# Graph neural network over edges: softmax, GCN, gated and PNA aggregation layers

A Trainium2 kernel in raw Bass, and a series of changes to it. Each change is traced through the code, then its result is given.

The kernel makes seven passes over 200000 edges, held as two overlapping halves of 196 blocks of 512 edges, in 49 trips of four blocks. In the six gathering passes GpSimd fetches node rows by index and the Tensor engine turns them into columns in PSUM. The Vector engine then runs segmented scans over those columns (in STAT, statistics), and the Scalar engine evaluates functions and copies PSUM out. Each `Ring` holds four semaphores, one per block of a trip, and `done` turns pass, trip, block and distance back into the count to wait for. Between passes the Tensor engine runs node products through the two banks of `pm`, which the Vector engine hands back through `s_po`.

## The inputs

The reference program's inputs, by name, type and shape:

~~~text
x: float32 [6250, 64]
src: int32 [200000]
dst: int32 [200000]
edge_attr_128: float32 [200000, 128]
edge_attr_16: float32 [200000, 16]
edge_attr_64: float32 [200000, 64]
L0_gnn_W: float32 [64, 64]
L0_gnn_b: float32 [64]
L1_gnn_W1: float32 [64, 64]
L1_gnn_b1: float32 [64]
L1_gnn_W2: float32 [64, 64]
L1_gnn_b2: float32 [64]
L2_gnn_fc_w: float32 [128, 256]
L2_gnn_fc_b: float32 [128]
L2_gnn_bn1_w: float32 [128]
L2_gnn_bn1_b: float32 [128]
L2_gnn_bn2_w: float32 [64]
L2_gnn_bn2_b: float32 [64]
L3_gnn_We: float32 [2, 16, 64]
L3_gnn_be: float32 [2, 64]
L3_gnn_Wpre: float32 [2, 128, 64]
L3_gnn_bpre: float32 [2, 64]
L3_gnn_Wpost: float32 [2, 448, 64]
L3_gnn_bpost: float32 [2, 64]
L3_gnn_Wlin: float32 [2, 64, 64]
L3_gnn_blin: float32 [2, 64]
L3_gnn_gamma: float32 [2, 64]
L3_gnn_beta: float32 [2, 64]
~~~

## The kernel

This version passes the check below. Parts that the changes do not touch are left out, as marked.

~~~python
import concourse.bass as bass
from concourse import mybir
from contextlib import ExitStack
N, E, F = 6250, 200000, 64
P = 128
NT = -(-N // P)
NP = NT * P
LAST = N - (NT - 1) * P
J = 4
BLK = P * J
U = 4
NB = -(-(-(-(E // 2) // BLK)) // U) * U
H = NB * BLK
IT = NB // U
BASE1 = E - H
OVER = H - BASE1
BIG = 3e38
SOFT, GCN1, GCN2, STAT, MSG, PNA1, PNA2 = range(7)
GATHER = (SOFT, GCN1, GCN2, STAT, PNA1, PNA2)
SCANS = (SOFT, GCN1, GCN2, MSG, PNA1, PNA2)
PNA = (PNA1, PNA2)
UNITS = {SOFT: 3, GCN1: 1, GCN2: 1, MSG: 1, PNA1: 3, PNA2: 3}
GS = 4
GROUPS = [(a, min(a + GS, NT)) for a in range(0, NT, GS)]
NG = len(GROUPS)
class Ring:
    def __init__(self, sem, name, adds):
        self.sems = [sem(f"{name}{u}") for u in range(U)]
        self.adds, self.base, total = adds, {}, 0
        for p in range(7):
            self.base[p] = total
            total += adds.get(p, 0) * IT
    def done(self, engine, p, i, u, back=0):
        own = u >= back
        value = i * self.adds[p] + (self.base[p] + self.adds[p] * own)
        if not (isinstance(value, int) and value <= 0):
            engine.wait_ge(self.sems[u - back if own else u - back + U], value)
    def all_done(self, engine, p):
        for u in range(U):
            engine.wait_ge(self.sems[u], self.base[p] + IT * self.adds[p])
def gnn_kernel(nc, x, src, dst, ea128, ea16, ea64, W0, b0, W1, b1, W2, b2, fcw, fcb, bn1w, bn1b,
               bn2w, bn2b, We, be, Wpre, bpre, Wpost, bpost, Wlin, blin, gamma, beta, out):
    f32, bf16, i32, u16 = mybir.dt.float32, mybir.dt.bfloat16, mybir.dt.int32, mybir.dt.uint16
    ALU, ACT, AX = mybir.AluOpType, mybir.ActivationFunctionType, mybir.AxisListType
    dram = lambda name, shape, dt=f32: nc.dram_tensor(name, shape, dt, kind="Internal").ap()
    keep_d = dram("keep_d", (2, H), bf16)
# ... lines 47 to 51 left out
    with ctx:
        sb = lambda name, shape, dt=f32: ctx.enter_context(nc.sbuf_tensor(name, shape, dt))
        pb = lambda name, shape, dt=f32: ctx.enter_context(nc.psum_tensor(name, shape, dt))
        sem = lambda name: ctx.enter_context(nc.semaphore(name))
# ... lines 56 to 104 left out
        B = {n: sb("B" + n, [P, k * F]) for n, k in (
# ... lines 106 to 121 left out
        s_col = ring("s_col", one(GATHER))
        s_tev = ring("s_tev", one((STAT,)))
        s_cus = ring("s_cus", one(GATHER))
        s_hot = ring("s_hot", one((SOFT,)))
        s_hus = ring("s_hus", one((SOFT,)))
# ... lines 127 to 138 left out
        s_lk = ring("s_lk", {SOFT: 3, MSG: 3, **one((GCN1, GCN2, STAT, *PNA), 0)})
        s_c, s_ld, s_w, s_wp, s_wc, s_wd = (sem(n) for n in ("s_c", "s_ld", "s_w", "s_wp", "s_wc", "s_wd"))
        s_kw, s_kd, s_dve, s_pre, s_zero = (sem(n) for n in ("s_kw", "s_kd", "s_dve", "s_pre", "s_zero"))
        s_h, s_cum, s_cnt, s_end, s_endg, s_r0, s_free = (sem(n) for n in (
            "s_h", "s_cum", "s_cnt", "s_end", "s_endg", "s_r0", "s_free"))
        s_oh, s_ohm = sem("s_oh"), sem("s_ohm")
        s_a2s, s_a2d = sem("s_a2s"), sem("s_a2d")
        s_p2s, s_p2d = sem("s_p2s"), sem("s_p2d")
        s_in, s_tr, s_tc, s_mm, s_po = (sem(n) for n in ("s_in", "s_tr", "s_tc", "s_mm", "s_po"))
        s_tb, s_td, s_fin, s_t1, s_bn = (sem(n) for n in ("s_tb", "s_td", "s_fin", "s_t1", "s_bn"))
        s_go = sem("s_go")
        block = ctx.enter_context(nc.Block())
        def feats(w, c):
            return feat[:, w, c * P:(c + 1) * P]
        ENDS = (SOFT, GCN1, GCN2, MSG, PNA1, PNA2)
        CALLS = [
            (lambda w, c: tmp[:, w, :], F, 1, lambda c: w0T[:, :], F),
            (lambda w, c: xres[:, w, :], F, 1, lambda c: w1s[:, :], F),
            (lambda w, c: tmp[:, w, :], F, 1, lambda c: w2s[:, :], F),
            (lambda w, c: xres[:, w, :], F, 1, lambda c: wsT[:, :], 2 * F),
# ... lines 159 to 164 left out
        STEPS = [(k, g, c) for k, call in enumerate(CALLS) for g in range(NG) for c in range(call[2])]
        first_step = {k: next(n for n, s in enumerate(STEPS) if s[0] == k) for k in range(len(CALLS))}
        calls_before = {SOFT: 0, GCN1: 2, GCN2: 3, STAT: 5, MSG: 5, PNA1: 6, PNA2: 8}
        LOADED = 16 * (4 + 2 * 10 + 6 + 4 + 8 + 2)
        TABLE = {GCN1: 16, GCN2: 32, STAT: 64, PNA1: 80, PNA2: 96}
        SKIP = OVER % BLK
        assert OVER // BLK == 1
        wide = feat[:, :, :].rearrange("p w c -> p (w c)").bitcast(i32)
        EW = 2 * H // P
# ... lines 174 to 179 left out
        def _(sp):
            nload = 0
            def load(o, i):
                nonlocal nload
                sp.dma_start(o, i).then_inc(s_ld, 16)
                nload += 1
# ... lines 186 to 232 left out
            sp.wait_ge(s_kd, 32)
            def attr_load(p, i, u):
                if p not in (SOFT, STAT, MSG, *PNA):
                    return
                (s_abs if p == MSG else s_col).done(sp, p, i, u, back=2)
                b = blk(i, u)
                for h, e0 in ((0, 0), (1, BASE1)):
                    rows = bass.ds(b * BLK + e0, BLK)
                    if p == SOFT:
                        to = attr[:, u % 2, 0:2 * J * F].rearrange("p (j h c) -> p j h c", j=J, h=2)[:, :, h, :]
                        of = ea64[rows, :].rearrange("(p j) c -> p j c", j=J)
                    elif p == STAT:
                        to = attr[:, u % 2, h * J * P:(h + 1) * J * P]
                        of = ea128[rows, :].rearrange("(p j) c -> p (j c)", j=J)
                    elif p in PNA:
                        to = attr[:, u % 2, h * F:h * F + F]
                        of = ea16[rows, :].rearrange("(p j) c -> p (j c)", j=J)
                    if p == MSG:
                        for part in range(2):
                            sp.dma_start(attr[h * F:h * F + F, u % 2, part * BLK:(part + 1) * BLK],
                                         total_d[bass.ds(b, 1), part * F:part * F + F, h, :]
                                         .rearrange("a c n -> (a c) n")).then_inc(s_att.sems[u], 16)
                    else:
                        sp.dma_start(to, of).then_inc(s_att.sems[u], 16)
            def mask_load(p, i, u):
                if p not in SCANS or u % 2:
                    return
                s_res.done(sp, p, i, u, back=U - 1)
                for h in range(2):
                    sp.dma_start(keep[h * F:h * F + F, u // 2, :],
                                 keep_d[h:h + 1, bass.ds(blk(i, u) * BLK, 2 * BLK)].broadcast_to([F, 2 * BLK]))\
                      .then_inc(s_kee.sems[u], 16)
            ntab = 0
            for p in range(7):
                if p == MSG:
                    s_out.all_done(sp, STAT)
                for u in range(U):
                    mask_load(p, 0, u)
                    attr_load(p, 0, u)
                with sp.Fori(1, IT) as i:
                    for u in range(U):
                        mask_load(p, i, u)
                        attr_load(p, i, u)
                if p == STAT:
                    s_out.all_done(sp, STAT)
                    sp.dma_start(eT[:, 0, 0:BLK - SKIP], total_d[OVER // BLK, :, 1, SKIP:BLK]).then_inc(s_t1, 16)
                    continue
                s_out.all_done(sp, p)
                r, k = (runs3_d, 3) if UNITS[p] == 3 else (runs1_d, 1)
                if p > 0:
                    sp.wait_ge(s_free, ENDS.index(p))
# ... lines 284 to 298 left out
        def _(g):
# ... lines 300 to 303 left out
            g.memset(valid[:, :], 1.0).then_inc(s_c, 1)
            g.iota(iota[:, :], pattern=[[1, P]], base=0, channel_multiplier=0,
                   allow_small_or_imprecise_dtypes=True).then_inc(s_c, 1)
            g.wait_ge(s_c, 6)
            g.affine_select(out=ident[:, :], in_=ident[:, :], compare_op=ALU.is_equal, fill=0.0, base=0,
                            pattern=[[-1, P]], channel_multiplier=1).then_inc(s_c, 1)
            g.affine_select(out=tri[:, :], in_=tri[:, :], compare_op=ALU.is_ge, fill=0.0, base=0,
                            pattern=[[1, P]], channel_multiplier=-1).then_inc(s_c, 1)
            g.affine_select(out=valid[:, :], in_=valid[:, :], compare_op=ALU.is_ge, fill=0.0, base=LAST - 1,
                            pattern=[[0, 1]], channel_multiplier=-1).then_inc(s_c, 1)
            def rows(p, i, u):
                s_idx.done(g, p, i, u)
                s_col.done(g, p, i, u, back=U)
                g.sem_inc(s_go, 1)
                tables = {SOFT: [x], GCN1: [table_d[0]], GCN2: [table_d[1]], STAT: [tsrc_d, tdst_d],
                          PNA1: [table_d[2]], PNA2: [table_d[3]]}[p]
                for n, table in enumerate(tables):
                    for h in range(2):
                        for j in range(J):
                            to = gat[:, u, n, j, h, :] if p == STAT else \
                                gat1[:, u, (j * 2 + h) * F:(j * 2 + h + 1) * F]
                            idx = (idx_src, idx_dst)[n][:, u, h * J + j:h * J + j + 1]
                            g.indirect_dma_start(out=to, out_offset=None, in_=table,
                                                 in_offset=bass.IndirectOffsetOnAxis(ap=idx, axis=0))\
                             .then_inc(s_gat.sems[u], 16)
            nend = 0
            for p in range(7):
                if p != MSG:
                    if p != SOFT:
                        g.wait_ge(s_td, TABLE[p])
                    for u in range(U):
                        rows(p, 0, u)
                    with g.Fori(1, IT) as i:
                        for u in range(U):
                            rows(p, i, u)
                if p == STAT:
                    continue
                g.wait_ge(s_end, 1)
                s_out.all_done(g, p)
                if p > 0:
                    g.wait_ge(s_free, ENDS.index(p))
                r, k = (runs3_d, 3) if UNITS[p] == 3 else (runs1_d, 1)
                for w in range(NT):
                    g.indirect_dma_start(out=feat[:, w, F:F + k * F], out_offset=None, in_=r,
# ... lines 348 to 350 left out
        def _(pe):
            mm = nc.tensor.matmul
            pe.wait_ge(s_c, 9)
            pe.wait_ge(s_ld, LOADED)
            def tp(o, i, k):
                return nc.tensor.transpose(o, i, ident[0:k, 0:k])
            pe.wait_ge(s_wp, 1)
            tp(pm[0:F, 0, 0:F], wraw0[:, :], F)
            tp(pm[0:F, 0, F:F + P], fcraw[:, 0:F], P)
            tp(pm[0:F, 0, F + P:F + 2 * P], fcraw[:, F:2 * F], P)
            for l in range(2):
                tp(pm[0:F, 0, 2 * P + F + 16 * l:2 * P + F + 16 * l + 16], weS[:, l, :], 16)
# ... lines 363 to 366 left out
            last.then_inc(s_w, 1)
            pe.wait_ge(s_wp, 2)
            for l in range(2):
                for c in range(4):
                    mm(pe_[:, l, c * F:(c + 1) * F], wpostT[:, l, c, :], wlin[:, l, :], start=True, stop=True)
                mm(pe_[:, l, 4 * F:5 * F], vecb[:, l, 1, :], wlin[:, l, :], start=True, stop=True)
                mm(pe_[:, l, 5 * F:6 * F], vecb[:, l, 0, :], wbot[:, l, :], start=True, stop=True)
                last = mm(pe_[0:16, l, 6 * F:7 * F], weST[:, l, :], wbot[:, l, :], start=True, stop=True)
            last.then_inc(s_w, 1)
            pe.wait_ge(s_wc, 1)
            pe.wait_ge(s_wd, 16 * 16)
            def turn_features(p, i, u):
                if p not in (STAT, *PNA):
                    return
                s_att.done(pe, p, i, u)
                s_eC.done(pe, p, i, u, back=1)
                if p == STAT:
                    for h in range(2):
                        for j in range(J):
                            last = nc.tensor.transpose(pe_[:, h, j:BLK:J], attr[:, u % 2, (h * J + j) * P:(h * J + j + 1) * P], ident[:, :])
                else:
                    last = nc.tensor.transpose(pe_[:, 0, 0:P], attr[:, u % 2, 0:P], ident[:, :])
                last.then_inc(s_eT.sems[u], 1)
            def columns(p, i, u):
                if p == MSG:
                    return
                s = u % 2
                s_gat.done(pe, p, i, u)
                if p != STAT:
                    s_cus.done(pe, p, i, u, back=2)
                if p == SOFT:
                    s_att.done(pe, p, i, u)
                if p == STAT:
                    s_tev.done(pe, p, i, u, back=2)
                if p in (STAT, *PNA):
                    s_eC.done(pe, p, i, u)
                if p == STAT:
                    for h in range(2):
                        to = (pm[:, h, :], pt[:, 1 + h, :])[s]
                        mm(to, weT[:, :], eT[:, s, h * BLK:(h + 1) * BLK], start=True, stop=False, skip_group_check=True)
                        for j in range(J):
                            for n in range(2):
                                last = mm(to[:, j:BLK:J], gat[:, u, n, j, h, :], ident[:, :],
                                          start=False, stop=(n == 1), skip_group_check=True)
                else:
                    for j in range(J):
                        to = pm[:, s, j:BLK:J]
                        if p == SOFT:
                            mm(to, attr[:, u % 2, j * P:(j + 1) * P], ident[:, :], start=True, stop=False, skip_group_check=True)
                        if p in PNA:
                            mm(to, wblk[:, PNA.index(p), j, :], eT[:, s, 0:P], start=True, stop=False, skip_group_check=True)
                        last = mm(to, gat1[:, u, j * P:(j + 1) * P], ident[:, :],
                                  start=(p in (GCN1, GCN2)), stop=True, skip_group_check=True)
                last.then_inc(s_col.sems[u], 1)
            def turn_back(p, i, u):
                if p == SOFT:
                    s_hot.done(pe, p, i, u)
                    for n in range(2 * J):
                        last = mm(ph[:, 0:NT], hot_lo[:, u % 2, n, :], hot_hi[:, u % 2, n, :],
                                  start=False, stop=False, skip_group_check=True)
                    last.then_inc(s_hus.sems[u], 1)
                if p == STAT:
                    return
                s_res.done(pe, p, i, u)
                s_rev.done(pe, p, i, u, back=1)
                for k in range(UNITS[p]):
                    for j in range(J):
                        last = nc.tensor.transpose(pt[:, k, j * P:(j + 1) * P], res[:, u % 2, k, 1 + j:1 + BLK:J], ident[:, :])
                last.then_inc(s_row.sems[u], 1)
            small = 0
            def small_product(n, o, w, v):
                pe.wait_ge(s_p2s, n)
                mm(o, w, v, start=True, stop=True).then_inc(s_p2d, 1)
            def node_matmuls(calls):
                steps = [n for n, s in enumerate(STEPS) if s[0] in calls]
                def turn(n):
                    k, gr, c = STEPS[n]
                    rows_, width = CALLS[k][0], CALLS[k][1]
                    if n == first_step[k]:
                        pe.wait_ge(s_in, k + 1)
                    if n >= 2:
                        pe.wait_ge(s_tc, n - 1)
                    a, z = GROUPS[gr]
                    for w in range(a, z):
                        last = nc.tensor.transpose(pe_[0:width, n % 2, (w - a) * P:(w - a + 1) * P], rows_(w, c), ident[:, :])
                    last.then_inc(s_tr, 1)
                def product(n):
                    k, gr, c = STEPS[n]
                    _, width, chunks, weight, cols = CALLS[k]
                    G = k * NG + gr
                    pe.wait_ge(s_tc, n + 1)
                    if c == 0 and G >= 2:
                        pe.wait_ge(s_po, G - 1)
                    a, z = GROUPS[gr]
                    for w in range(a, z):
                        last = mm(pm[:, G % 2, (w - a) * cols:(w - a + 1) * cols], aT[0:width, n % 2, (w - a) * P:(w - a + 1) * P],
                                  weight(c), start=(c == 0 and w == a), stop=(c == chunks - 1), skip_group_check=True)
                    last.then_inc(s_mm, 1)
                turn(steps[0])
                for n in steps:
                    if n + 1 <= steps[-1] and STEPS[n + 1][0] == STEPS[n][0]:
                        turn(n + 1)
                        product(n)
                    else:
                        product(n)
                        if n + 1 <= steps[-1]:
                            turn(n + 1)
            for p in range(7):
                if p == SOFT:
                    pe.wait_ge(s_wc, 2)
                    mm(ph[:, 0:NT], hot_lo[:, 1, 0, :], hot_hi[:, 1, 0, :], start=True, stop=False, skip_group_check=True).then_inc(s_h, 1)
                if p != SOFT:
                    pe.wait_ge(s_po, calls_before[p] * NG)
                turn_features(p, 0, 0)
                columns(p, 0, 0)
                turn_features(p, 0, 1)
                def body(i, end):
                    for u in range(U):
                        nxt, nx2 = (i + (u + 1) // U, (u + 1) % U), (i + (u + 2) // U, (u + 2) % U)
                        if not (end and u + 1 >= U):
                            columns(p, *nxt)
                        if not (end and u + 2 >= U):
                            turn_features(p, *nx2)
                        turn_back(p, i, u)
                body(0, False)
                with pe.Fori(1, IT - 1) as i:
                    body(i, False)
                body(IT - 1, True)
                if p == SOFT:
                    pe.wait_ge(s_zero, 2)
                    mm(ph[:, 0:NT], hot_lo[:, 0, 0, :], hot_hi[:, 0, 0, :], start=False, stop=True, skip_group_check=True).then_inc(s_h, 1)
                    pe.wait_ge(s_cnt, 1)
                    mm(ph[:, 64:64 + NT], tri[:, :], cnt[:, :], start=True, stop=True)
                    mm(ph[:, 128:128 + NT], ones[:, :], cnt[:, :], start=True, stop=True).then_inc(s_cum, 1)
                    for w in range(NT):
                        pe.wait_ge(s_oh, w + 1)
                        mm(ph[:, 256:256 + NT], hot_lo[:, w % 2, 0, :], hot_hi[:, w % 2, 0, :],
                           start=(w == 0), stop=(w == NT - 1), skip_group_check=True).then_inc(s_ohm, 1)
                    small_product(1, ph[:, 384:385], ones[:, :], col1[:, 0:1])
                    node_matmuls([0])
# ... lines 507 to 512 left out
                elif p == STAT:
                    pe.wait_ge(s_p2s, 2)
                    for h in range(2):
                        for part in range(2):
# ... lines 517 to 533 left out
        def _(act):
            A = nc.scalar.activation
            def masks(p, i, u):
                if p not in (SOFT, *PNA) or u % 2:
                    return
                v = u // 2
                s_kee.done(act, p, i, u)
                s_res.done(act, p, i, u, back=U - 1)
                if p in PNA:
                    A(pos[:, v, :], keep[:, v, :], ACT.Copy, scale=-BIG, bias=BIG)
                A(neg[:, v, :], keep[:, v, :], ACT.Copy, scale=BIG, bias=-BIG).then_inc(s_neg.sems[u], 1)
# ... lines 545 to 558 left out
            def features(p, i, u):
                s_eT.done(act, p, i, u)
                s_col.done(act, p, i, u, back=2)
                s = u % 2
                if p == STAT:
                    A(eT[:, s, :], pe_[:, :, :].rearrange("p h n -> p (h n)"), ACT.Copy).then_inc(s_eC.sems[u], 1)
                else:
                    A(eT[:, s, 0:P], pe_[:, 0, 0:P], ACT.Copy).then_inc(s_eC.sems[u], 1)
            def scaled_gate(i, u):
                s_att.done(act, MSG, i, u)
                s_res.done(act, MSG, i, u, back=2)
                A(dif[:, u % 2, 0:BLK], attr[:, u % 2, 0:BLK], ACT.Identity, scale=bnsc[:, 0:1], bias=bnbi[:, 0:1])\
                    .then_inc(s_zg.sems[u], 1)
            def logs(i, u):
                s_abs.done(act, MSG, i, u)
                A(expd[:, u % 2, :], expd[:, u % 2, :], ACT.Exp).then_inc(s_e1.sems[u], 1)
                s_e1.done(act, MSG, i, u)
                A(expd[:, u % 2, :], expd[:, u % 2, :], ACT.Ln, bias=1.0).then_inc(s_ln.sems[u], 1)
            def body(p, i, end):
                for u in range(U):
                    nxt, nx2 = (i + (u + 1) // U, (u + 1) % U), (i + (u + 2) // U, (u + 2) % U)
                    if p in (STAT, *PNA) and not (end and u + 2 >= U):
                        features(p, *nx2)
                    masks(p, i, u)
                    s = u % 2
                    if p == SOFT:
                        s_dif.done(act, p, i, u)
                        A(expd[:, s, :], dif[:, s, :], ACT.Exp).then_inc(s_exp.sems[u], 1)
                    if p == STAT:
                        s_col.done(act, p, i, u)
                        s_out.done(act, p, i, u, back=2)
                        s_cus.done(act, p, i, u, back=2)
                        for h in range(2):
                            last = A(expd[:, s, h * BLK:(h + 1) * BLK], (pm[:, h, :], pt[:, 1 + h, :])[s], ACT.Copy)
                        last.then_inc(s_tev.sems[u], 1)
                        s_tev.done(act, p, i, u)
                        act.dma_start(total_d[bass.ds(blk(i, u), 1), :, :, :].rearrange("a p h n -> (a p) (h n)"),
                                      expd[:, s, :]).then_inc(s_out.sems[u], 16)
                        continue
                    if p == MSG:
                        if not (end and u + 1 >= U):
                            scaled_gate(*nxt)
                            logs(*nxt)
                        s_sp.done(act, p, i, u)
                        A(dif[:, s, 0:BLK], dif[:, s, 0:BLK], ACT.Exp).then_inc(s_sg.sems[u], 1)
                    rows_out(p, i, u)
            def node_copies(calls):
                for n, (k, gr, c) in enumerate(STEPS):
                    if k not in calls:
                        continue
                    act.wait_ge(s_tr, n + 1)
                    if n >= 2:
                        act.wait_ge(s_mm, n - 1)
                    width, cols = CALLS[k][1], (GROUPS[gr][1] - GROUPS[gr][0]) * P
                    A(aT[0:width, n % 2, 0:cols], pe_[0:width, n % 2, 0:cols], ACT.Copy).then_inc(s_tc, 1)
            asked = 0
            def small(o, i, f, **kw):
                nonlocal asked
                asked += 1
                act.wait_ge(s_a2s, asked)
                A(o, i, f, **kw).then_inc(s_a2d, 1)
            act.wait_ge(s_wc, 1)
            for p in range(7):
                if p in (STAT, *PNA):
                    features(p, 0, 0)
                    features(p, 0, 1)
                if p == MSG:
                    small(col1[:, 2:4], col1[:, 0:2], ACT.Sqrt)
                    act.wait_ge(s_wc, 3)
                    scaled_gate(0, 0)
                    logs(0, 0)
                body(p, 0, False)
                with act.Fori(1, IT - 1) as i:
                    body(p, i, False)
                body(p, IT - 1, True)
                if p == SOFT:
                    small(dinv[:, :], mu[:, :], ACT.Sqrt)
                    small(amp[:, :], mu[:, :], ACT.Ln)
                    small(mu[:, :], var[:, :], ACT.Ln, bias=1.0)
                    small(tmp[:, :, :], tmp[:, :, :], ACT.Exp)
                    small(tmp2[:, :, :], tmp2[:, :, :], ACT.Exp)
                    node_copies([0])
# ... lines 641 to 662 left out
        def _(dve):
            V = nc.vector
            TT, TS, STT, SCAN = V.tensor_tensor, V.tensor_scalar, V.scalar_tensor_tensor, V.tensor_tensor_scan
            chain = 0
            def link(ins):
                nonlocal chain
                chain += 1
                ins.then_inc(s_dve, 1)
                dve.wait_ge(s_dve, chain)
            asked = [0, 0]
            def ask_scalar():
                asked[0] += 1
                dve.sem_inc(s_a2s, 1)
                dve.wait_ge(s_a2d, asked[0])
            def ask_tensor():
                asked[1] += 1
                dve.sem_inc(s_p2s, 1)
                dve.wait_ge(s_p2d, asked[1])
# ... lines 681 to 694 left out
            def copy_indices(p, i, u, new):
                b = new
                last = TS(idx_src[:, u, :].rearrange("p (h j) -> p h j", h=2), src_all[:, :, bass.ds(b, 1), :].rearrange("p h a j -> p h (a j)"), 0.0, None, ALU.add)
                if p == STAT:
                    last = TS(idx_dst[:, u, :].rearrange("p (h j) -> p h j", h=2), dst_all[:, :, bass.ds(b, 1), :].rearrange("p h a j -> p h (a j)"), 0.0, None, ALU.add)
                last.then_inc(s_idx.sems[u], 1)
# ... lines 701 to 730 left out
            for s in range(2):
                link(V.memset(hot_lo[:, s, 0, :], 0.0))
                link(V.memset(hot_hi[:, s, 0, :], 0.0))
            dve.sem_inc(s_wc, 1)
            dve.wait_ge(s_h, 1)
            def scan(p, u, k, mask, data, mul=False, low=False):
                s = u % 2
                return SCAN(res[:, s, k, 1:BLK + 1], mask, data, res[:, 1 - s, k, BLK:BLK + 1],
                            ALU.mult if mul else ALU.add, ALU.add if mul else ALU.min if low else ALU.max)
            def scaled(i, u):
                s = u % 2
                s_att.done(dve, MSG, i, u)
                TS(dif[:, s, BLK:], attr[:, u % 2, BLK:2 * BLK], bnsc[:, 1:2], bnbi[:, 1:2], ALU.mult, ALU.add)\
                    .then_inc(s_lk.sems[u], 1)
                dve.wait_ge(s_lk.sems[u], i * s_lk.adds[MSG] + (s_lk.base[MSG] + 1))
                s_zg.done(dve, MSG, i, u)
                STT(expd[:, s, :], dif[:, s, :], -1.0, dif[:, s, :], ALU.mult, ALU.min).then_inc(s_abs.sems[u], 1)
            def step(p, i, u, end):
                s, v, half = u % 2, u // 2, slice((u % 2) * BLK, (u % 2) * BLK + BLK)
                nlink = 0 if p != MSG else 1
                def chained(ins):
                    nonlocal nlink
                    nlink += 1
                    ins.then_inc(s_lk.sems[u], 1)
                    dve.wait_ge(s_lk.sems[u], i * s_lk.adds[p] + (s_lk.base[p] + nlink))
                if p in GATHER:
                    (s_tev if p == STAT else s_col).done(dve, p, i, u)
                    if not end:
                        copy_indices(p, i, u, i * U + (u + U))
                if p in SCANS:
                    s_row.done(dve, p, i, u, back=2)
                    s_res.done(dve, p, i, u, back=1)
                if p in (SOFT, *PNA):
                    s_neg.done(dve, p, i, u - u % 2)
                elif p in SCANS:
                    s_kee.done(dve, p, i, u - u % 2)
                col = pm[:, s, :]
                if p in (GCN1, GCN2):
                    last = scan(p, u, 0, keep[:, v, half], col, mul=True)
                    last.then_inc(s_res.sems[u], 1)
                    s_res.done(dve, p, i, u)
                    dve.sem_inc(s_cus.sems[u], 1)
                elif p in PNA:
                    scan(p, u, 0, keep[:, v, half], col, mul=True)
                    scan(p, u, 1, pos[:, v, half], col, low=True)
                    scan(p, u, 2, neg[:, v, half], col).then_inc(s_res.sems[u], 1)
                    s_res.done(dve, p, i, u)
                    dve.sem_inc(s_cus.sems[u], 1)
                elif p == SOFT:
                    V.tensor_copy(res[:, s, 0, 0:1], res[:, 1 - s, 0, BLK:BLK + 1])
                    chained(scan(p, u, 0, neg[:, v, half], col))
                    R = res[:, s, 0, 1:BLK + 1]
                    chained(TT(dif[:, s, 0:BLK], res[:, s, 0, 0:BLK], neg[:, v, half], ALU.add))
                    TT(dif[:, s, BLK:], col, R, ALU.subtract)
                    TT(dif[:, s, 0:BLK], dif[:, s, 0:BLK], R, ALU.subtract).then_inc(s_dif.sems[u], 1)
                    s_hus.done(dve, p, i, u, back=2)
                    for hot, part, n in ((hot_lo, dlo, P), (hot_hi, dhi, NT)):
                        last = TT(hot[:, s, :, :].rearrange("p (h j) c -> p h j c", h=2),
# ... lines 789 to 791 left out
                    s_exp.done(dve, p, i, u)
                    chained(TT(mex[:, :], col, expd[:, s, BLK:], ALU.mult))
                    dve.sem_inc(s_cus.sems[u], 1)
                    scan(p, u, 1, expd[:, s, 0:BLK], expd[:, s, BLK:], mul=True)
                    scan(p, u, 2, expd[:, s, 0:BLK], mex[:, :], mul=True).then_inc(s_res.sems[u], 1)
                    s_res.done(dve, p, i, u)
                elif p == STAT:
                    for h in range(2):
                        last = V.bn_stats(stats[:, bass.ds(i * U + (u + h * NB), 1), :].rearrange("p a k -> p (a k)"),
                                          expd[:, s, h * BLK:(h + 1) * BLK])
                    last.then_inc(s_cus.sems[u], 1)
                elif p == MSG:
                    if not (end and u + 1 >= U):
                        scaled(i + (u + 1) // U, (u + 1) % U)
                    s_ln.done(dve, p, i, u)
                    STT(dif[:, s, 0:BLK], dif[:, s, 0:BLK], 0.0, expd[:, s, 0:BLK], ALU.min, ALU.subtract).then_inc(s_sp.sems[u], 1)
                    chained(STT(mex[:, :], dif[:, s, BLK:], 0.0, expd[:, s, BLK:], ALU.max, ALU.add))
                    s_sg.done(dve, p, i, u)
                    chained(TT(mex[:, :], mex[:, :], dif[:, s, 0:BLK], ALU.mult))
                    scan(p, u, 0, keep[:, v, half], mex[:, :], mul=True).then_inc(s_res.sems[u], 1)
            def edge_pass(p):
                if p in SCANS:
                    link(V.memset(res[:, 1, :, BLK:BLK + 1], 0.0))
                if p in GATHER and p != SOFT:
                    for u in range(U):
                        copy_indices(p, 0, u, u)
                if p == MSG:
                    scaled(0, 0)
                for u in range(U):
                    step(p, 0, u, False)
                with dve.Fori(1, IT - 1) as i:
                    for u in range(U):
                        step(p, i, u, False)
                for u in range(U):
                    step(p, IT - 1, u, True)
            over_f = lambda a: a.unsqueeze(2).broadcast_to([P, NT, F])
            over_w = lambda a, n=NT: a.unsqueeze(1).broadcast_to([P, n, F])
            by_f = lambda a: a.rearrange("p w c -> p c w")
            part = lambda k: feat[:, :, k * F:(k + 1) * F]
            def keep_valid(a):
                link(TS(a[:, NT - 1, :], a[:, NT - 1, :], valid[:, 0:1], None, ALU.mult))
            def layer_norm(a, t, o):
                link(V.reduce_sum(mu[:, :], a, axis=AX.X))
                link(TS(mu[:, :], mu[:, :], 1.0 / F, None, ALU.mult))
                link(TT(a, a, over_f(mu[:, :]), ALU.subtract))
                link(TT(t, a, a, ALU.mult))
                link(V.reduce_sum(var[:, :], t, axis=AX.X))
                link(TS(var[:, :], var[:, :], 1.0 / F, 1e-5, ALU.mult, ALU.add))
                ask_scalar()
                link(V.reciprocal(var[:, :], var[:, :]))
                link(TT(o, a, over_f(var[:, :]), ALU.mult))
# ... lines 843 to 858 left out
            def node_call(k, post):
                dve.sem_inc(s_in, 1)
                cols = CALLS[k][4]
                nstep = [n for n, s in enumerate(STEPS) if s[0] == k]
                for g, (a, z) in enumerate(GROUPS):
                    last = nstep[0] + (g + 1) * CALLS[k][2]
                    dve.wait_ge(s_mm, last)
                    G = k * NG + g
                    post(a, z, pm[:, G % 2, 0:(z - a) * cols].rearrange("p (n c) -> p n c", c=cols)).then_inc(s_po, 1)
                dve.wait_ge(s_po, (k + 1) * NG)
            def ends(p):
                n = ENDS.index(p) + 1
                dve.wait_ge(s_endg, n * NT * 16)
                dve.wait_ge(s_r0, n * 16)
            def whole_sum(k):
                link(TT(tmp[:, :, :], over_w(row0[:, 0:F]), over_f(flag[:, :]), ALU.mult))
                link(TT(part(k), part(k), tmp[:, :, :], ALU.add))
                link(TT(part(k), part(k), over_f(full[:, :]), ALU.mult))
            def table_free(p):
                if p in TABLE:
                    dve.wait_ge(s_td, TABLE[p])
            def counts():
                dve.wait_ge(s_hus.sems[U - 1], s_hus.base[SOFT] + IT)
                link(V.memset(hot_lo[:, 0, 0, :], 0.0))
                link(V.memset(hot_hi[:, 0, 0, :], 0.0))
# ... lines 884 to 929 left out
            def extreme(k, op, sign):
                link(TS(mu[:, :], flag[:, :], 1.0, sign * BIG, ALU.subtract, ALU.mult))
                link(TT(tmp[:, :, :], over_w(row0[:, (k - 1) * F:k * F]), over_f(flag[:, :]), ALU.mult))
                link(TT(tmp[:, :, :], tmp[:, :, :], over_f(mu[:, :]), ALU.add))
            T, T2 = tmp[:, :, :], tmp2[:, :, :]
            X, TAB = xres[:, :, :], tab[:, :, :]
# ... lines 936 to 1025 left out
                def post(a, z, o):
                    link(TT(tmp[:, a:z, :], o[:, :, F:2 * F], amp[:, a:z].unsqueeze(2).broadcast_to([P, z - a, F]), ALU.mult))
                    return TT(tmp[:, a:z, :], tmp[:, a:z, :], o[:, :, 0:F], ALU.add)
# ... lines 1029 to 1041 left out
_INS = ["x", "src", "dst", "edge_attr_128", "edge_attr_16", "edge_attr_64", "L0_gnn_W", "L0_gnn_b",
# ... lines 1043 to 1046 left out
def kernel(**inputs):
# ... lines 1048 to 1053 left out
    for name in _INS:
        a = _np.ascontiguousarray(inputs[name])
        arrays[f"in_{name}_dram"] = a
        args.append(nc.dram_tensor(f"in_{name}_dram", a.shape, _mybir.dt.from_np(a.dtype), kind="ExternalInput").ap())
    args.append(nc.dram_tensor("out_0_dram", (6250, 64), _mybir.dt.float32, kind="ExternalOutput").ap())
# ... lines 1059 to 1062 left out
~~~

## The check

Each version is built for the chip and then run in the instruction-level simulator with its race detector on. The run must end, and the outputs must be finite and agree with the reference within bounds. A version can fail by a data race (a PSUM bank conflict among them), a semaphore race, a deadlock, NaN or inf, wrong values, a read of memory that it has not written, or a refusal by the build. The simulator fills memory that was never written with NaN and refuses most reads of bytes that still belong to an earlier tile.

## Change 1, to the kernel above

~~~diff
--- before.py
+++ after.py
@@ -475,8 +475,7 @@
                 if p == SOFT:
                     pe.wait_ge(s_wc, 2)
                     mm(ph[:, 0:NT], hot_lo[:, 1, 0, :], hot_hi[:, 1, 0, :], start=True, stop=False, skip_group_check=True).then_inc(s_h, 1)
-                if p != SOFT:
-                    pe.wait_ge(s_po, calls_before[p] * NG)
+                pe.wait_ge(s_po, calls_before[p] * NG)
                 turn_features(p, 0, 0)
                 columns(p, 0, 0)
                 turn_features(p, 0, 1)
@@ -488,8 +487,7 @@
                         if not (end and u + 2 >= U):
                             turn_features(p, *nx2)
                         turn_back(p, i, u)
-                body(0, False)
-                with pe.Fori(1, IT - 1) as i:
+                with pe.Fori(0, IT - 1) as i:
                     body(i, False)
                 body(IT - 1, True)
                 if p == SOFT:
~~~

The change makes the Tensor engine wait on `s_po` in every pass, with a count of zero in SOFT, and moves its first `body` iteration into the hardware loop. Two things are to be checked: whether the `back` waits in `columns`, `turn_features` and `turn_back` ask at `i` = 0 only for counts already reachable, and whether `pe.wait_ge(s_po, 0)` builds and passes before any `node_call`.

`Ring.done` computes `value = i * self.adds[p] + (self.base[p] + self.adds[p] * own)`, and `base[p]` sums 49 trips of every earlier pass. `s_cus` rises by one per block, so its base is 0 in SOFT, 49 in GCN1, 98 in GCN2 and 196 in PNA1, which is what each of its four semaphores holds once the earlier passes have ended. A `back` wait that reaches into the previous trip asks at `i` = 0 for `base[p]`, whether that zero is literal or held by the loop. The loop form differs in one way: `value` is no Python integer, so a wait for 0 is issued instead of skipped. `Fori(0, IT - 1)` runs trips 0 to 47 and `body(IT - 1, True)` runs 48, so the instruction order stays.

`calls_before[SOFT]` is 0, so the new wait is for 0 on `s_po`. `node_call` raises `s_po` with `.then_inc(s_po, 1)`, and its first call follows SOFT's edges. The test is "at least", and a count of 0 meets it. The number is a plain constant like GCN1's 26, so it builds and passes.

Verdict: it passes the check.

Result: the version passed the check.

## Change 2, on top of change 1

~~~diff
--- before.py
+++ after.py
@@ -31,10 +31,10 @@
             self.base[p] = total
             total += adds.get(p, 0) * IT
     def done(self, engine, p, i, u, back=0):
-        own = u >= back
-        value = i * self.adds[p] + (self.base[p] + self.adds[p] * own)
-        if not (isinstance(value, int) and value <= 0):
-            engine.wait_ge(self.sems[u - back if own else u - back + U], value)
+        if u >= back:
+            engine.wait_ge(self.sems[u - back], i * self.adds[p] + (self.base[p] + self.adds[p]))
+        else:
+            engine.wait_ge(self.sems[u - back + U], i * self.adds[p] + self.base[p])
     def all_done(self, engine, p):
         for u in range(U):
             engine.wait_ge(self.sems[u], self.base[p] + IT * self.adds[p])
@@ -266,10 +266,7 @@
             for p in range(7):
                 if p == MSG:
                     s_out.all_done(sp, STAT)
-                for u in range(U):
-                    mask_load(p, 0, u)
-                    attr_load(p, 0, u)
-                with sp.Fori(1, IT) as i:
+                with sp.Fori(0, IT) as i:
                     for u in range(U):
                         mask_load(p, i, u)
                         attr_load(p, i, u)
@@ -331,9 +328,7 @@
                 if p != MSG:
                     if p != SOFT:
                         g.wait_ge(s_td, TABLE[p])
-                    for u in range(U):
-                        rows(p, 0, u)
-                    with g.Fori(1, IT) as i:
+                    with g.Fori(0, IT) as i:
                         for u in range(U):
                             rows(p, i, u)
                 if p == STAT:
@@ -392,8 +387,7 @@
                     return
                 s = u % 2
                 s_gat.done(pe, p, i, u)
-                if p != STAT:
-                    s_cus.done(pe, p, i, u, back=2)
+                s_cus.done(pe, p, i, u, back=2)
                 if p == SOFT:
                     s_att.done(pe, p, i, u)
                 if p == STAT:
@@ -460,7 +454,7 @@
                     a, z = GROUPS[gr]
                     for w in range(a, z):
                         last = mm(pm[:, G % 2, (w - a) * cols:(w - a + 1) * cols], aT[0:width, n % 2, (w - a) * P:(w - a + 1) * P],
-                                  weight(c), start=(c == 0 and w == a), stop=(c == chunks - 1), skip_group_check=True)
+                                  weight(c), start=(c == 0), stop=(c == chunks - 1), skip_group_check=True)
                     last.then_inc(s_mm, 1)
                 turn(steps[0])
                 for n in steps:
@@ -585,7 +579,6 @@
                     if p == STAT:
                         s_col.done(act, p, i, u)
                         s_out.done(act, p, i, u, back=2)
-                        s_cus.done(act, p, i, u, back=2)
                         for h in range(2):
                             last = A(expd[:, s, h * BLK:(h + 1) * BLK], (pm[:, h, :], pt[:, 1 + h, :])[s], ACT.Copy)
                         last.then_inc(s_tev.sems[u], 1)
@@ -625,8 +618,7 @@
                     act.wait_ge(s_wc, 3)
                     scaled_gate(0, 0)
                     logs(0, 0)
-                body(p, 0, False)
-                with act.Fori(1, IT - 1) as i:
+                with act.Fori(0, IT - 1) as i:
                     body(p, i, False)
                 body(p, IT - 1, True)
                 if p == SOFT:
@@ -752,7 +744,7 @@
                     ins.then_inc(s_lk.sems[u], 1)
                     dve.wait_ge(s_lk.sems[u], i * s_lk.adds[p] + (s_lk.base[p] + nlink))
                 if p in GATHER:
-                    (s_tev if p == STAT else s_col).done(dve, p, i, u)
+                    s_col.done(dve, p, i, u)
                     if not end:
                         copy_indices(p, i, u, i * U + (u + U))
                 if p in SCANS:
@@ -796,7 +788,7 @@
                 elif p == STAT:
                     for h in range(2):
                         last = V.bn_stats(stats[:, bass.ds(i * U + (u + h * NB), 1), :].rearrange("p a k -> p (a k)"),
-                                          expd[:, s, h * BLK:(h + 1) * BLK])
+                                          (pm[:, h, :], pt[:, 1 + h, :])[s])
                     last.then_inc(s_cus.sems[u], 1)
                 elif p == MSG:
                     if not (end and u + 1 >= U):
@@ -815,9 +807,7 @@
                         copy_indices(p, 0, u, u)
                 if p == MSG:
                     scaled(0, 0)
-                for u in range(U):
-                    step(p, 0, u, False)
-                with dve.Fori(1, IT - 1) as i:
+                with dve.Fori(0, IT - 1) as i:
                     for u in range(U):
                         step(p, i, u, False)
                 for u in range(U):
~~~

The change folds the peeled first iterations into their loops, makes `done` always wait, has `bn_stats` read PSUM directly, and sets `start` on every `c == 0` product. Two things are to be checked: whether `columns` cannot overwrite `pm` or `pt` until `bn_stats` has read them, and whether each partial sum in a `pm` bank keeps its written-bits until its last chunk is added.

In STAT `columns` waits with `back=2` on both `s_cus` and `s_tev`. Slot `u % 2` returns after two blocks, `bn_stats` raises `s_cus` and the Scalar copies raise `s_tev`, so both readers finish before `pm` or `pt` is overwritten. In `product`, `start=(c == 0)` makes every `w` clear the whole bank's written-bits, so in a call of several chunks all but the last `w` would lose chunk 0. That second fault raises no error; only the final comparison could meet it.

The two readers of one block remain. The Scalar engine waits for `s_col` and `s_out`, then copies `(pm[:, h, :], pt[:, 1 + h, :])[s]`. The Vector engine now also starts on `s_col.done(dve, p, i, u)` and reads the same tuple. In block 0 both read `pm[:, 0, :]`, one full bank on 128 partitions. The Scalar engine issues `features` for block 2 first, so `bn_stats` can read earlier, and no wait on `s_cus` holds the copy behind it. The Trainium skill's page "PSUM — Partial Sum Buffer" counts two reads of one bank and quadrant as a collision, so these unordered reads race.

Verdict: it fails with a data race.

Result: the version failed with a data race.

~~~text
PsumBankConflict: PSUM bank conflict (core 0): Activation READ(pm) and the earlier DVE READ(pm) both use PSUM bank 0, partitions 0-31, and nothing orders them: the earlier instruction is DVE instruction #3239 and engine Activation is only synchronized with DVE instructions through #3232. Two engines may not access one 2048-byte PSUM bank within the same 32-partition quadrant at the same time, reads included and whether or not their bytes overlap (here partitions 0-127 on DVE and 0-127 on Activation): the bank is one single-ported RAM per partition and the hardware does not arbitrate. On trn2 the NEFF runs to completion and NRT reports TRAINIUM_NC_ERROR_TYPE_PSUM_COLLISION (NRT_EXEC_COMPLETED_WITH_ERR, code 1004), a colliding read can return corrupted data and a colliding Activation or DVE write is mostly dropped; measured for every pairing of a PE write, an Activation read or write and a DVE read or write in one block, clean across quadrants and across banks. Order the two with a semaphore wait, or put them on different banks. (neuron-cc's scheduler fences such pairs, in a pass concourse does not run; Tile serializes the accesses to each PSUM bank.)
[cut]
~~~

## Change 3, to the kernel above

~~~diff
--- before.py
+++ after.py
@@ -331,9 +331,7 @@
                 if p != MSG:
                     if p != SOFT:
                         g.wait_ge(s_td, TABLE[p])
-                    for u in range(U):
-                        rows(p, 0, u)
-                    with g.Fori(1, IT) as i:
+                    with g.Fori(0, IT) as i:
                         for u in range(U):
                             rows(p, i, u)
                 if p == STAT:
@@ -475,8 +473,7 @@
                 if p == SOFT:
                     pe.wait_ge(s_wc, 2)
                     mm(ph[:, 0:NT], hot_lo[:, 1, 0, :], hot_hi[:, 1, 0, :], start=True, stop=False, skip_group_check=True).then_inc(s_h, 1)
-                if p != SOFT:
-                    pe.wait_ge(s_po, calls_before[p] * NG)
+                pe.wait_ge(s_po, calls_before[p] * NG)
                 turn_features(p, 0, 0)
                 columns(p, 0, 0)
                 turn_features(p, 0, 1)
@@ -817,9 +814,7 @@
                         copy_indices(p, 0, u, u)
                 if p == MSG:
                     scaled(0, 0)
-                for u in range(U):
-                    step(p, 0, u, False)
-                with dve.Fori(1, IT - 1) as i:
+                with dve.Fori(0, IT - 1) as i:
                     for u in range(U):
                         step(p, i, u, False)
                 for u in range(U):
~~~

The change folds the first iteration of the GpSimd and Vector edge loops into `Fori` and lets the Tensor engine wait on `s_po` in SOFT too. Two things are to be checked: whether `step` at a loop-held `i` of zero waits for the same counts and addresses the same blocks as the peeled copy, and whether `rows` at `i` = 0 asks `s_col` only for a count already reached.

`step` uses `i` in wait counts and in indices. At zero, `i * self.adds[p]` vanishes and leaves `base[p]` or `base[p] + adds[p]`, for a literal and a loop-held zero alike; a wait for 0 that was skipped is now issued and is met at once. `copy_indices(p, i, u, i * U + (u + U))` fetches blocks 4 to 7 in trip 0 and 192 to 195 in trip 47. `bn_stats` fills entries 0 to 3 and 196 to 199 in trip 0. The slots `u % 2` and `u // 2` contain no `i`. Trips 0 to 47 and the tail's 48 make 49 rounds per semaphore.

`s_col.done(g, p, i, u, back=U)` never finds `u >= 4`, so it asks `sems[u]` for `i + base[p]`. `columns` adds one per block, which gives bases of 0, 49, 98, 147, 196 and 245 in the six gathering passes. At `i` = 0 that is the earlier passes' total, which needs no gather of this pass. Later trips ask for the previous trip's reader of the same slot. The `s_po` wait in SOFT is for 0, and a count of 0 satisfies it.

Verdict: it passes the check.

Result: the version passed the check.

## Change 4, on top of change 3

~~~diff
--- before.py
+++ after.py
@@ -31,10 +31,10 @@
             self.base[p] = total
             total += adds.get(p, 0) * IT
     def done(self, engine, p, i, u, back=0):
-        own = u >= back
-        value = i * self.adds[p] + (self.base[p] + self.adds[p] * own)
-        if not (isinstance(value, int) and value <= 0):
-            engine.wait_ge(self.sems[u - back if own else u - back + U], value)
+        if u >= back:
+            engine.wait_ge(self.sems[u - back], i * self.adds[p] + (self.base[p] + self.adds[p]))
+        else:
+            engine.wait_ge(self.sems[u - back + U], i * self.adds[p] + self.base[p])
     def all_done(self, engine, p):
         for u in range(U):
             engine.wait_ge(self.sems[u], self.base[p] + IT * self.adds[p])
@@ -266,10 +266,7 @@
             for p in range(7):
                 if p == MSG:
                     s_out.all_done(sp, STAT)
-                for u in range(U):
-                    mask_load(p, 0, u)
-                    attr_load(p, 0, u)
-                with sp.Fori(1, IT) as i:
+                with sp.Fori(0, IT) as i:
                     for u in range(U):
                         mask_load(p, i, u)
                         attr_load(p, i, u)
@@ -485,8 +482,7 @@
                         if not (end and u + 2 >= U):
                             turn_features(p, *nx2)
                         turn_back(p, i, u)
-                body(0, False)
-                with pe.Fori(1, IT - 1) as i:
+                with pe.Fori(0, IT - 1) as i:
                     body(i, False)
                 body(IT - 1, True)
                 if p == SOFT:
@@ -624,8 +620,7 @@
                     act.wait_ge(s_wc, 3)
                     scaled_gate(0, 0)
                     logs(0, 0)
-                body(p, 0, False)
-                with act.Fori(1, IT - 1) as i:
+                with act.Fori(0, IT - 1) as i:
                     body(p, i, False)
                 body(p, IT - 1, True)
                 if p == SOFT:
~~~

The change rewrites `Ring.done` as two branches that always emit a wait, and folds the first iterations of the Sync, Tensor and Scalar engine loops into `Fori`. Two things are to be checked: whether every wait that `done` now emits with a count of zero builds and passes at once, and whether the folded loops keep `attr`, `keep` and `eT` guarded at `i` = 0 of each pass.

A ring count adds `i * self.adds[p]`, `base[p]` and, for a slot in the same trip, `adds[p]`; no term is negative. It is zero where the slot lies one trip back, `i` is 0 and no earlier pass used the ring: `columns(p, 0, 0)` in SOFT asks `s_cus.sems[2]` for 0. A fresh semaphore meets "at least 0". The version it starts from already holds a literal wait of this kind, on `s_po` in SOFT, where `calls_before[p] * NG` is 0, so the form builds.

`attr` has two slots and `attr_load` waits with `back=2`. Outside MSG, block 2 of trip 0 asks `s_col.sems[0]` for `base[p] + 1`, raised by block 0's products, which read slot 0 in SOFT and in the other passes follow the transposes that read it; blocks 0 and 1 ask for `base[p]`, 147 in STAT. `mask_load` uses `back=U - 1`, so block 0 asks `s_res.sems[1]`, raised by the last scan of the two blocks that share that `keep` slot, for `base[p]`. `features` for blocks 0 and 1 stays before the loop, and block 2 asks `s_col.sems[0]` for `base[p] + 1` before rewriting `eT`. Sync makes 49 trips; the other two make 48 and the tail, so every slot stays guarded.

Verdict: it passes the check.

Result: the version passed the check.

## Change 5, to the kernel above

~~~diff
--- before.py
+++ after.py
@@ -266,10 +266,7 @@
             for p in range(7):
                 if p == MSG:
                     s_out.all_done(sp, STAT)
-                for u in range(U):
-                    mask_load(p, 0, u)
-                    attr_load(p, 0, u)
-                with sp.Fori(1, IT) as i:
+                with sp.Fori(0, IT) as i:
                     for u in range(U):
                         mask_load(p, i, u)
                         attr_load(p, i, u)
@@ -314,7 +311,6 @@
             def rows(p, i, u):
                 s_idx.done(g, p, i, u)
                 s_col.done(g, p, i, u, back=U)
-                g.sem_inc(s_go, 1)
                 tables = {SOFT: [x], GCN1: [table_d[0]], GCN2: [table_d[1]], STAT: [tsrc_d, tdst_d],
                           PNA1: [table_d[2]], PNA2: [table_d[3]]}[p]
                 for n, table in enumerate(tables):
~~~

The change folds the first iteration of the Sync engine's load loop into `Fori` and drops the `s_go` increment from `rows`, leaving that semaphore declared. Two things are to be checked: whether `mask_load` and `attr_load` at `i` = 0 wait for the same counts as the peeled copy, and whether the waits on `s_idx` and `s_col` hold back the first `indirect_dma_start` without an instruction between.

`attr_load` waits with `back=2` and `mask_load` with `back=U - 1`, and `i` enters their counts only as `i * self.adds[p]`. At zero this leaves `base[p]` for a slot of the previous trip and `base[p] + adds[p]` for one of this trip. In STAT blocks 0 and 1 ask `s_col.sems[2]` and `s_col.sems[3]` for 147, and block 2 asks `s_col.sems[0]` for 148, literal or loop-held. In SOFT the counts of 0, skipped as Python integers before, become waits that a fresh semaphore meets. `Fori(0, IT)` makes 49 trips in the same order as one peeled trip and 48 looped ones.

`rows` now reaches its gathers straight after `s_idx.done(g, p, i, u)` and `s_col.done(g, p, i, u, back=U)`. The Trainium skill's page "DMA: Bandwidth & Descriptors" places a semaphore wait on the issuing sequencer, before dispatch, so neither wait needs an instruction between it and the gathers. The dropped increment preceded the gathers and marked no data: `s_gat` reports them and `s_col` frees their slot. `s_go` stays declared at 0, and the gathers are still held back.

Verdict: it passes the check.

Result: the version passed the check.

## Change 6, on top of change 4

~~~diff
--- before.py
+++ after.py
@@ -470,7 +470,8 @@
                 if p == SOFT:
                     pe.wait_ge(s_wc, 2)
                     mm(ph[:, 0:NT], hot_lo[:, 1, 0, :], hot_hi[:, 1, 0, :], start=True, stop=False, skip_group_check=True).then_inc(s_h, 1)
-                pe.wait_ge(s_po, calls_before[p] * NG)
+                if p != SOFT:
+                    pe.wait_ge(s_po, calls_before[p] * NG)
                 turn_features(p, 0, 0)
                 columns(p, 0, 0)
                 turn_features(p, 0, 1)
@@ -809,7 +810,9 @@
                         copy_indices(p, 0, u, u)
                 if p == MSG:
                     scaled(0, 0)
-                with dve.Fori(0, IT - 1) as i:
+                for u in range(U):
+                    step(p, 0, u, False)
+                with dve.Fori(1, IT - 1) as i:
                     for u in range(U):
                         step(p, i, u, False)
                 for u in range(U):
~~~

The change restores the `p != SOFT` test around the Tensor engine's wait on `s_po` and peels the first iteration of the Vector engine's `step` loop again. Two things are to be checked: whether the peeled `step` calls and `Fori(1, IT - 1)` together cover each block once with unchanged semaphore counts, and whether SOFT's first `columns` needs no `s_po` wait before writing `pm`.

`step(p, 0, u, False)` for four values of `u` is trip 0, `Fori(1, IT - 1)` gives trips 1 to 47, and the tail gives trip 48: 49 trips of four blocks, 196 in all. In each later gathering pass `edge_pass` first copies indices for blocks 0 to 3; `step` at trip 0 copies 4 to 7, and at trip 47 it copies 192 to 195. Each `s_idx` semaphore thus gets 1 plus 48 increments. `done` gives `base[p]` or `base[p] + adds[p]` at a literal 0, the same numbers as at a loop-held 0, so every wait matches its event.

In the version it starts from, SOFT's wait on `s_po` was for `calls_before[SOFT] * NG`, which is 0. Any count meets that, so it held nothing before `columns(p, 0, 0)`. `pe.wait_ge(s_wc, 2)` and the waits on `s_gat` and `s_att` can hold that write, and all of them remain. The first node call, `node_matmuls([0])`, stands after SOFT's edge loop, so no node product waits in `pm` for a reader. GCN1 still asks for 26 and PNA2 for 104, so every real hand-over is kept.

Verdict: it passes the check.

Result: the version passed the check.
